# A change to a kernel

A Trainium2 kernel in raw Bass. Each change is traced through the code before it is run; then its result is given, and at the end why.

## The inputs

The reference program's inputs, by name, type and shape:

~~~text
x: float32 [4, 1024, 256]
cond_1024: float32 [4, 256]
ctx_1024: float32 [4, 77, 256]
mask_BxS2_bf1: bool [4, 77]
mask_SxS_bk0: bool [1024, 1024]
L0_xcond_adaLN_W: float32 [256, 2304]
L0_xcond_adaLN_b: float32 [2304]
L0_xcond_norm1_w: float32 [256]
L0_xcond_qkv_W: float32 [256, 768]
L0_xcond_attn_out_W: float32 [256, 256]
L0_xcond_normc_w: float32 [256]
L0_xcond_cq_W: float32 [256, 256]
L0_xcond_ck_W: float32 [256, 256]
L0_xcond_cv_W: float32 [256, 256]
L0_xcond_co_W: float32 [256, 256]
L0_xcond_norm2_w: float32 [256]
L0_xcond_mlp_W1: float32 [256, 1024]
L0_xcond_mlp_b1: float32 [1024]
L0_xcond_mlp_W2: float32 [1024, 256]
L0_xcond_mlp_b2: float32 [256]
L1_xcond_ln_gamma: float32 [256]
L1_xcond_ln_beta: float32 [256]
L1_xcond_Wq: float32 [256, 256]
L1_xcond_Wk: float32 [256, 256]
L1_xcond_Wv: float32 [256, 256]
L1_xcond_router_W: float32 [768, 3]
L1_xcond_router_b: float32 [3]
L1_xcond_e_w1: float32 [3, 768, 512]
L1_xcond_e_b1: float32 [3, 512]
L1_xcond_e_w2: float32 [3, 512, 256]
L1_xcond_e_b2: float32 [3, 256]
L1_xcond_gate_w1: float32 [768, 256]
L1_xcond_gate_b1: float32 [256]
L1_xcond_gate_w2: float32 [256, 256]
L1_xcond_gate_b2: float32 [256]
L1_xcond_out_w: float32 [256, 256]
L1_xcond_out_b: float32 [256]
L2_xcond_W_mod: float32 [256, 1536]
L2_xcond_b_mod: float32 [1536]
L2_xcond_W_qkv: float32 [256, 768]
L2_xcond_b_qkv: float32 [768]
L2_xcond_W_proj: float32 [256, 256]
L2_xcond_b_proj: float32 [256]
L2_xcond_W_qc: float32 [256, 256]
L2_xcond_b_qc: float32 [256]
L2_xcond_W_kvc: float32 [256, 512]
L2_xcond_b_kvc: float32 [512]
L2_xcond_W_cproj: float32 [256, 256]
L2_xcond_b_cproj: float32 [256]
L2_xcond_W_mlp1: float32 [256, 1024]
L2_xcond_b_mlp1: float32 [1024]
L2_xcond_W_mlp2: float32 [1024, 256]
L2_xcond_b_mlp2: float32 [256]
L3_xcond_Wq: float32 [256, 256]
L3_xcond_bq: float32 [256]
L3_xcond_Wkv: float32 [256, 512]
L3_xcond_bkv: float32 [512]
L3_xcond_Wp: float32 [256, 256]
L3_xcond_bp: float32 [256]
L3_xcond_Wss_q: float32 [256, 512]
L3_xcond_bss_q: float32 [512]
L3_xcond_Wss_kv: float32 [256, 512]
L3_xcond_bss_kv: float32 [512]
~~~

## The kernel

This version passes the check below. Parts that the changes do not touch are left out, as marked.

~~~python
from contextlib import ExitStack
import numpy as np
import concourse.bass as bass
from concourse import mybir
F32 = mybir.dt.float32
BF16 = mybir.dt.bfloat16
FP8 = mybir.dt.float8e4
U8 = mybir.dt.uint8
ALU = mybir.AluOpType
ACT = mybir.ActivationFunctionType
AX = mybir.AxisListType
P = 128
NB, SEQ, D = 4, 1024, 256
NT = SEQ // P
KT = D // P
H, HD = 16, 16
HG = 4
NG = H // HG
HALF = 512
NH = SEQ // HALF
# ... lines 21 to 26 left out
ROPE_N = SEQ // 2
# ... lines 28 to 34 left out
LIVE = 2
LIVE_W = NT // LIVE
PACE, PACE_FEW = 0.84, 0.8
MASKED = -float(2 ** 100)
MOD0, MOD2, MODQ, MODK = 0, 9 * D, 15 * D, 17 * D
MODN = 19 * D
# ... lines 41 to 49 stand in the diff
        ctx.enter_context(nc.allow_non_contiguous_dma(reason="vectors by feature, a few hundred elements each"))
        def sb(name, shape, dt=F32):
            return ctx.enter_context(nc.sbuf_tensor(name, shape, dt))
        def sem(name):
            return ctx.enter_context(nc.semaphore(name))
        X = sb("x_tok", [P, NB * NT, D])
        XN = sb("xn_tok", [P, NT, D])
        XT = sb("x_T", [P, KT, SEQ])
        BIG = sb("big", [P, 16384])
        PR = sb("probs", [P, 2, HG, SEQ])
        V = sb("v_self", [P, NT, H, 32])
        W = sb("weights", [P, 4096])
        MM = sb("mask_T", [P, NT, SEQ], FP8)
        VG = sb("v_group", [P, NT, HG, 32])
        OT = sb("o_T", [P, SEQ])
# ... lines 65 to 69 left out
        ident = sb("ident", [P, P])
        identb = sb("ident_b", [P, P], BF16)
# ... lines 72 to 77 left out
        ST = sb("bn_stats", [P, NT, 6])
        MV = sb("mean_var", [P, NT, 2])
        RS = sb("rstd", [P, NT])
        MHALF = sb("minus_half", [P, NT])
        NMP = sb("max_halves", [P, HG, NT, NH])
# ... lines 83 to 87 left out
        condT = sb("cond_T", [P, KT, NB])
        csT = sb("silu_cond_T", [P, KT, NB])
        A1 = sb("l1_scores_w", [P, KT, NB, NC + E3])
        V1T = sb("l1_v_T", [P, KT, NB, NC])
        NMK = sb("ring_marks", [P, 2])
        AKV = sb("l3_kv_scale", [P, KT, NB])
# ... lines 94 to 100 stand in the diff
        bigb = BIG[:, :].bitcast(BF16)
        QS = bigb[:, 0:16384].rearrange("p (h n) -> p h n", h=H)
        KS = bigb[:, 16384:32768].rearrange("p (h n) -> p h n", h=H)
# ... lines 104 to 119 left out
        xnf = XN[:, :, :].rearrange("p a b -> p (a b)")
        COS, SIN = xnf[:, 0:ROPE_N], xnf[:, ROPE_N:2 * ROPE_N]
# ... lines 122 to 129 left out
        CXT = xnf[:, 0:3 * KT * CTX].rearrange("p (v k n) -> p v k n", v=3, k=KT)
# ... lines 131 to 135 left out
        KCF = BIG[:, 0:3072].rearrange("p (l k b n) -> p l k b n", l=3, k=KT, b=NB)
        KCR = BIG[:, 3072:6144].rearrange("p (l k b n) -> p l k b n", l=3, k=KT, b=NB)
        KCP = BIG[:, 6144:10752].bitcast(BF16).rearrange("p (a l k b n) -> p a l k b n", a=3, l=3, k=KT, b=NB)
# ... lines 139 to 145 stand in the diff
        MRZ = NMT[0:NB, 0:64].bitcast(BF16)
        FEW_T, FEW_D, FEW_Q = NMP[:, 0], NMP[:, 1, :, 0], NMP[:, 2, 0, 0:1]
        FEW = NMP[0:1, 3, 0, 0:1].bitcast(mybir.dt.int32)
# ... lines 149 to 162 left out
        mmf = MM[:, :, :].rearrange("p a b -> p (a b)").bitcast(F32)
# ... lines 164 to 181 left out
        QKd = nc.dram_tensor("qk_parts", [3, 2 * D, SEQ], BF16, kind="Internal").ap()
        KCd = nc.dram_tensor("kc_parts", [3, 3, D, NB * P], BF16, kind="Internal").ap()
        VCd = nc.dram_tensor("vc_rows", [3, NB, P, H * 32], F32, kind="Internal").ap()
        MODd = nc.dram_tensor("mod_rows", [NB, MODN], F32, kind="Internal").ap()
        MKd = nc.dram_tensor("mask_rows", [2, NB, P], BF16, kind="Internal").ap()
        def sems(prefix, names):
            return [sem(prefix + n) for n in names.split()]
        x_in, cond_in, modw_in, ctx_in, l1w_in, const_in, small_in = sems("", "x_in cond_in mod_w_in ctx_in l1_w_in const_in small_in")
        mask_in, maskrow_in, kc_out, vc_out, mod_out, mrow_out = sems("", "mask_in mask_row_in kc_out vc_out mod_out mask_row_out")
        pe_prep, dve_prep, pool_prep, act_prep, pool_go = sems("", "pe_prep dve_prep pool_prep act_prep ctx_mean_var")
        w_in = [sem(f"w_in{l}") for l in range(4)]
        ln_st, ln_mv, ln_ep, ln_rs, ln_norm, ln_tp, ln_xt_a, ln_xt_d = sems("ln_", "stats mean_var eps rstd rows turned xT_act xT_dve")
        qk_ps, qk_t, qk_f, qk_h, qk_r, qk_m, qk_l, qk_out, cq_out = sems("qk_", "ps products full high rest middle low out cross_out")
        cs_in, krow_in, cst_a, cst_b = sems("", "cos_sin_in const_rows_in cross_stack0_in cross_stack1_in")
        stack_in = [sem(f"stack_in{g}") for g in range(NG)]
        v_ps, v_sb, vg_in, ring_full, ring_free = sems("", "v_ps v_rows v_group_in ring_full ring_free")
        nm_done, nmt_sb, nm_p1, nm_p2, nm_p3, nm_p4, nm_in = sems("nm_", "done turned high rest middle low in")
        st_full, ex_done, pv_done, acc_out, rec_done, at_done = sems("", "scores_T_full exp_done pv_done acc_out recip_done att_rows")
        c_full, c_free, c_nmT, c_nmt, c_p1, c_p2, c_p3, c_p4, c_nm_in = sems("c_", "max_full max_free nm_turned nm_sb nm_high nm_rest nm_middle nm_low nm_in")
        c_st, c_ex, c_pv, c_acc, c_tp, c_rec, c_at, kc_in = sems("c_", "scores_full exp_done pv_done acc_out turned recip att_rows kc_in")
        o_tp, o_xt_a, o_xt_d, o_ps, o_done = sems("o_", "turned xT_act xT_dve ps added")
        gate_in, bias_in, wg_done, bg_done, biased = sems("", "gate_in bias_in w_gated bias_gated biased")
        mg_in, mw_in, m_ps, m_h, m_ops, m_done, m_w2g, m_bg, m_biased = sems("m_", "gate_in w_in ps hidden out_ps added w2_gated bias_gated biased")
        v_zero, v_one, few_own = sems("", "v_zeroed v_ones few_differences")
        (e_v1b, e_ve, e_vesb, e_sc, e_mx, e_mxs, e_rl, e_px, e_sr, e_pxn, e_pt, e_ptsb, e_rt, e_r1, e_r2, e_r3, e_rex, e_r4, e_r5, e_rp, e_rpt, e_rptsb, e_hps, e_hsb, e_ops,
         e_ho, e_rot, e_rx_a, e_rx_d, e_fin, e_tg, e_yg, e_fd, e_pro, e_prd) = sems(
            "e_", "v_batch ve_ps ve_sb scores max max_scaled logits exp recip probs_n turned turned_sb router r_sum r_max r_shift r_exp r_den r_recip r_probs r_turned r_turned_sb "
# ... lines 209 to 224 stand in the diff
            return ap.rearrange("(c p) -> p c", p=P)
        def rowsview(ap):
            return ap.rearrange("(k p) m -> p k m", p=P)
# ... lines 228 to 232 left out
        def norm(l, b, i):
            return {0: 3 * b, 1: b + 12, 2: 3 * b + 16, 3: b + 28}[l] + i
# ... lines 235 to 238 left out
        def outs(l, b, i):
            return {0: 2 * b, 2: 2 * b + 8, 3: b + 16}[l] + i
# ... lines 241 to 248 left out
        def biases(l, b, i):
            return {2: 2 * b, 3: b + 8}[l] + i
        def key_tiles(few):
            return list(range(NT - LIVE, NT)) if few else list(range(NT))
# ... lines 253 to 258 left out
        def ring_order(few, with_max, with_tail):
            units = max_uses(few) if with_max else []
            at = min(len(units), 3 if few else 8)
# ... lines 262 to 293 left out
                return s * RINGN + PRO
            return s * RINGN + PRO + (BODY - 2) + (g - 1) * BODY
        @block.sync
# ... lines 297 to 302 stand in the diff
            sp.dma_start(MWB[:, :, MODK:MODN], rowsview(io[L3 + "Wss_kv"])).then_inc(modw_in, 16)
            for a, z, n in ((MOD0, MOD2, L0 + "adaLN_b"), (MOD2, MODQ, L2 + "b_mod"), (MODQ, MODK, L3 + "bss_q"), (MODK, MODN, L3 + "bss_kv")):
                sp.dma_start(MBIAS[:, a:z], bcast(io[n], NB)).then_inc(modw_in, 16)
# ... lines 306 to 314 left out
            sp.dma_start(MRU, io["cross_mask"]).then_inc(maskrow_in, 16)
# ... lines 316 to 323 left out
            for b in range(NB):
                sp.dma_start(X[:, b * NT:(b + 1) * NT, :], io["x"][b].rearrange("(t p) d -> p t d", p=P)).then_inc(x_in, 16)
# ... lines 326 to 328 left out
            sp.wait_ge(dve_prep, at(DVE_PREP, "mod_b"))
            sp.dma_start(MODd, MROW).then_inc(mod_out, 16)
            sp.wait_ge(dve_prep, at(DVE_PREP, "kc_parts"))
            for a in range(3):
                for l in range(3):
                    sp.dma_start(KCd[a, l].rearrange("(k p) n -> p k n", p=P), KCP[:, a, l].rearrange("p k b n -> p k (b n)")).then_inc(kc_out, 16)
            for l in range(3):
                sp.wait_ge(dve_prep, at(DVE_PREP, f"vc_{l}"))
                sp.dma_start(VCd[l].rearrange("b p n -> p b n"), VCS.rearrange("p b h d -> p b (h d)")).then_inc(vc_out, 16)
# ... lines 338 to 347 stand in the diff
            sp.wait_ge(mrow_out, 2 * 16)
            sp.wait_ge(pe_prep, len(PE_PREP))
            sp.wait_ge(dve_prep, len(DVE_PREP))
            def load_gate(l, b, chunk, dst, done):
                base = {0: MOD0, 2: MOD2}[l]
                sp.dma_start(dst[:, :], MODd[bass.ds(b, 1), base + chunk * D:base + (chunk + 1) * D].broadcast_to([P, D])).then_inc(done, 16)
            def self_dma(l, b):
                s, n = selfs(l, b), norm(l, b, 0)
# ... lines 356 to 380 left out
            def cross_dma(l, b):
# ... lines 382 to 389 left out
                for r in range(6):
                    sp.dma_start(KC[r * HD:(r + 1) * HD, :, :], KCd[K_PARTS[r], li][:, bass.ts(b, P)].rearrange("(h d) n -> d h n", d=HD)).then_inc(kc_in, 16)
                sp.dma_start(KC[MASK_ROW:MASK_ROW + 1, :, :], MKd[0 if l == 0 else 1, bass.ds(b, 1), :].rearrange("a (c n) -> a c n", c=1).broadcast_to([1, H, P])).then_inc(kc_in, 16)
                sp.dma_start(KC[MAX_ROW:ROWS, :, :], io["k_rows"][1:4, 0:H * P].rearrange("r (h n) -> r h n", h=H)).then_inc(kc_in, 16)
                sp.dma_start(VC[:, :, :], VCd[li, bass.ds(b, 1)].rearrange("a p (h d) -> p (a h) d", h=H)).then_inc(kc_in, 16)
# ... lines 395 to 438 left out
            with sp.Fori(0, NB) as b:
                cross_dma(3, b)
                sp.wait_ge(o_done, outs(3, b, 0) * 4 + 4)
                sp.dma_start(io["y"][bass.ds(b, 1)].rearrange("a (t p) d -> p (a t) d", p=P), X[:, bass.ts(b, NT), :]).then_inc(y_out, 16)
            sp.wait_ge(y_out, 16 * NB)
        @block.tensor
        def _(pe):
            def mm(out, lhsT, rhs, first=True, last=True):
                return pe.matmul(out, lhsT, rhs, start=first, stop=last)
            pe.wait_ge(cond_in, 16)
            pe.wait_ge(const_in, 16)
# ... lines 450 to 455 stand in the diff
            for i in range(10):
                if i == 5:
                    pe.wait_ge(dve_prep, at(DVE_PREP, "mod_a"))
                lo, hi = mod_chunks[i]
                for kt in range(KT):
                    last = mm(PS[0:NB, 1 + i % 5, 0:hi - lo], (condT if hi <= MOD2 else csT)[:, kt, :], MWB[:, kt, lo:hi], kt == 0, kt == 1)
                if i in (4, 9):
                    last.then_inc(pe_prep, 1)
            pe.wait_ge(dve_prep, at(DVE_PREP, "mod_b"))
            for c in range(MODN // P):
                last = pe.transpose(PS[:, 0, c * NB:(c + 1) * NB], MROW[:, c * P:(c + 1) * P], ident[0:NB, 0:NB])
            last.then_inc(pe_prep, 1)
            pe.wait_ge(dve_prep, at(DVE_PREP, "ctx_rows"))
            for v in range(3):
                for kt in range(KT):
                    for b in range(NB):
                        last = pe.transpose(PS[:, 1 + v * KT + kt, b * NC:(b + 1) * NC], CTK[:, v, b, kt * P:(kt + 1) * P], ident[0:NC, 0:NC])
            last.then_inc(pe_prep, 1)
            pe.wait_ge(dve_prep, at(DVE_PREP, "ctx_T"))
            for l in range(3):
                for m in range(KT):
                    for kt in range(KT):
                        last = mm(PS[:, 1 + l * KT + m, 0:CTX], KCW[:, l, kt, m * P:(m + 1) * P], CXT[:, l, kt, :], kt == 0, kt == 1)
            last.then_inc(pe_prep, 1)
            pe.wait_ge(dve_prep, at(DVE_PREP, "kc"))
            pe.wait_ge(l1w_in, 7 * 16)
            for i, w in enumerate((W1K, W1V)):
                for m in range(KT):
                    for kt in range(KT):
                        last = mm(PS[:, 1 + i * KT + m, 0:CTX], w[:, kt, m * P:(m + 1) * P], CXT[:, 0, kt, :], kt == 0, kt == 1)
            last.then_inc(pe_prep, 1)
            for m in range(KT):
                for kt in range(KT):
                    last = pe.transpose(PS[:, 5, (m * KT + kt) * P:(m * KT + kt + 1) * P], W1Q[:, kt, m * P:(m + 1) * P], ident[:, :])
            last.then_inc(pe_prep, 1)
            pe.wait_ge(dve_prep, at(DVE_PREP, "wq_T"))
            for m in range(KT):
                for kt in range(KT):
                    last = mm(PS[:, 6 + m, 0:CTX], W1QT[:, kt, m * P:(m + 1) * P], K1T[:, kt, :], kt == 0, kt == 1)
            last.then_inc(pe_prep, 1)
            pe.wait_ge(dve_prep, at(DVE_PREP, "l1_kv"))
            for l in range(3):
                if l:
                    pe.wait_ge(dve_prep, at(DVE_PREP, f"vc_{l - 1}"))
                for b in range(NB):
# ... lines 501 to 514 stand in the diff
                    pe.wait_ge(ln_norm, n * 8 + t + 1)
                    for ft in range(KT):
                        last = pe.transpose(PS[:, ft * 2 + t // 4, (t % 4) * P:(t % 4 + 1) * P], XN[:, t, ft * P:(ft + 1) * P], ident[:, :])
                    if t % 4 == 3:
                        last.then_inc(ln_tp, 1)
            def project_pe(n, tiles, free, f0):
                for i, (w, col, rot) in enumerate(tiles):
                    for hf in range(NH):
# ... lines 523 to 529 left out
                        for kt in range(KT):
                            last = mm(PS[:, bank, :], w[:, kt, col:col + P], XT[:, kt, hf * HALF:(hf + 1) * HALF], kt == 0, kt == 1)
                        if rot is not None:
                            for kt in range(KT):
                                last = mm(PS[:, bank + 1, :], Wrot[:, kt, rot:rot + P], XT[:, kt, hf * HALF:(hf + 1) * HALF], kt == 0, kt == 1)
                        last.then_inc(qk_ps, 1)
            def self_pe(l, b):
                s, n = selfs(l, b), norm(l, b, 0)
                tiles = [(Wqkv, m * P + a * D, (m * P + a * D) if l == 0 else None) for m in range(KT) for a in range(2)]
                project_pe(n, tiles, qk_t if l == 0 else qk_f, 8 * b if l == 0 else qsteps(l, b, 0))
                for t in range(NT):
                    for kt in range(KT):
                        last = mm(PS[:, t // 2, (t % 2) * D:(t % 2 + 1) * D], XT[:, kt, t * P:(t + 1) * P], Wqkv[:, kt, 2 * D:3 * D], kt == 0, kt == 1)
# ... lines 543 to 553 left out
            def attend_pe(l, s, few):
# ... lines 555 to 566 left out
                def ring_op(op, ring, g):
# ... lines 568 to 570 left out
                    elif op[0] == "nm":
                        pe.wait_ge(nm_done, s * NG + g + 1)
                        pe.transpose(PS[0:HG * NT, 0, 0:P], NMG[:, :], ident[:, :]).then_inc(ring_full, 2)
# ... lines 574 to 660 left out
            def cross_pe(l, b):
# ... lines 662 to 675 left out
                pe.transpose(PS[:, 0, 0:P], NM[:, :, :].rearrange("p h t -> p (h t)"), ident[:, :]).then_inc(c_nmT, 1)
# ... lines 677 to 734 left out
            pe.wait_ge(pool_prep, POOL_WROT)
# ... lines 736 to 749 left out
            def layer1_pe(b):
# ... lines 751 to 777 left out
                def hidden(q, w, col):
# ... lines 779 to 783 left out
                    mm(PS[:, 4 + q % 4, :], VE[:, col:col + P], PT[0:NC, hf * HALF:(hf + 1) * HALF], False, True).then_inc(e_hps, 1)
# ... lines 785 to 815 left out
                for i in range(4):
# ... lines 817 to 821 left out
                    for t in (2 * i, 2 * i + 1):
                        c0 = (t % 2) * D
                        for kt in range(KT):
                            mm(PS[:, 4 + (i % 2) * 2, c0:c0 + D], XT[:, kt, t * P:(t + 1) * P], OW[:, kt, :], kt == 0, False)
                        mm(PS[:, 4 + (i % 2) * 2, c0:c0 + D], PTR[:, t * P:(t + 1) * P], B2O, False, True)
                        for kt in range(KT):
                            mm(PS[:, 5 + (i % 2) * 2, c0:c0 + D], GT[:, kt, t * P:(t + 1) * P], GW2[:, kt, :], kt == 0, False)
                        last = mm(PS[:, 5 + (i % 2) * 2, c0:c0 + D], ONE, GB2, False, True)
# ... lines 830 to 836 left out
            with pe.Fori(0, NB) as b:
                norm_pe(norm(3, b, 0))
# ... lines 839 to 841 left out
        def _(dve):
            def step(ins, name):
                ins.then_inc(dve_prep, 1)
                assert done.append(name) is None and DVE_PREP[len(done) - 1] == name, name
            def wait(name):
                dve.wait_ge(dve_prep, at(DVE_PREP, name))
            done = []
            dve.memset(CRS[:, :, :], 0.0)
            dve.memset(MRZ, 0.0)
# ... lines 851 to 856 stand in the diff
                    dve.wait_ge(pe_prep, at(PE_PREP, "mod_a" if i == 0 else "mod_b"))
                last = dve.tensor_tensor(MROW[:, lo:hi], PS[0:NB, 1 + i % 5, 0:hi - lo], MBIAS[:, lo:hi], ALU.add)
                if i in (4, 9):
                    step(last, "mod_a" if i == 4 else "mod_b")
            dve.wait_ge(pe_prep, at(PE_PREP, "mod_T"))
            step(dve.tensor_copy(MODC[:, :, :], PS[:, 0, 0:MODN // P * NB].rearrange("p (c b) -> p c b", b=NB)), "mod_T")
            dve.wait_ge(small_in, 15 * 16)
            wait("mod_T")
            for n, scale, shift in ((0, MOD0 + D, MOD0), (1, MOD0 + 4 * D, MOD0 + 3 * D), (2, MOD0 + 7 * D, MOD0 + 6 * D), (3, None, None),
                                    (4, MOD2 + D, MOD2), (5, None, None), (6, MOD2 + 4 * D, MOD2 + 3 * D), (7, MODQ, MODQ + D)):
                for kt in range(KT):
                    A, B = AB[:, n, kt, 0, :], AB[:, n, kt, 1, :]
                    if n < 3:
                        dve.tensor_scalar(A, MODC[:, scale // P + kt, :], 1.0, LNW[:, n, kt:kt + 1], ALU.add, ALU.mult)
                    elif n == 3:
                        dve.tensor_scalar(A, MODC[:, 0, :], 0.0, LNW[:, 3, kt:kt + 1], ALU.mult, ALU.add)
                    elif n == 5:
                        dve.memset(A, 1.0)
                    else:
                        dve.tensor_scalar(A, MODC[:, scale // P + kt, :], 1.0, None, ALU.add)
                    if n == 3:
                        last = dve.tensor_scalar(B, MODC[:, 0, :], 0.0, LNW[:, 4, kt:kt + 1], ALU.mult, ALU.add)
# ... lines 879 to 882 left out
            step(last, "ab")
            dve.wait_ge(ctx_in, 5 * 16)
            for b in range(NB):
                last = dve.bn_stats(CST[:, b, :], CTK[:, 0, b, :])
            step(last, "ctx_stats")
            wait("ctx_stats")
# ... lines 889 to 892 left out
            dve.wait_ge(pool_prep, POOL_CTX)
# ... lines 894 to 897 left out
            dve.wait_ge(pe_prep, at(PE_PREP, "ctx_T"))
# ... lines 899 to 905 left out
            dve.wait_ge(pe_prep, at(PE_PREP, "kc"))
            dve.wait_ge(pool_prep, POOL_ZERO)
# ... lines 908 to 915 left out
            wait("kc")
            full, rest = BIG[:, 0:3072], BIG[:, 3072:6144]
            part = [BIG[:, 6144 + a * 1536:6144 + (a + 1) * 1536].bitcast(BF16) for a in range(3)]
            step(dve.tensor_copy(part[0], full), "kc_high")
            wait("kc_high")
            step(dve.tensor_tensor(rest, full, part[0], ALU.subtract), "kc_rest")
            wait("kc_rest")
            step(dve.tensor_copy(part[1], rest), "kc_middle")
            wait("kc_middle")
            step(dve.tensor_tensor(part[2], rest, part[1], ALU.subtract), "kc_parts")
            dve.wait_ge(pe_prep, at(PE_PREP, "l1_kv"))
# ... lines 927 to 929 left out
            step(last, "l1_kv")
            dve.wait_ge(pe_prep, at(PE_PREP, "wq_T"))
            step(dve.tensor_copy(W1QT.rearrange("p k m -> p (k m)"), PS[:, 5, :]), "wq_T")
            dve.wait_ge(pe_prep, at(PE_PREP, "l1_a"))
            for m in range(KT):
                last = dve.tensor_copy(A1[:, m, :, 0:NC], PS[:, 6 + m, 0:CTX].rearrange("p (b n) -> p b n", b=NB))
            step(last, "l1_a")
            for l in range(3):
                dve.wait_ge(pe_prep, at(PE_PREP, f"vc_{l}"))
                if l:
                    dve.wait_ge(vc_out, l * 16)
                for b in range(NB):
# ... lines 942 to 944 left out
                    else:
                        last = dve.tensor_tensor(VCS[0:NC, b, :, 0:HD], src, (BV, BV3)[l - 1][0:NC, :].rearrange("p (h d) -> p h d", h=H), ALU.add)
                step(last, f"vc_{l}")
            dve.wait_ge(maskrow_in, 16)
            dve.memset(MRF[:, NC:P], 0.0)
            step(dve.tensor_copy(MRF[:, 0:NC], MRU), "mask_row_f")
# ... lines 951 to 987 stand in the diff
                    last = dve.bn_aggr(MV[:, t, :], ST[:, t, :])
                last.then_inc(ln_mv, 1)
                dve.wait_ge(ln_rs, n + 1)
                for t in range(NT):
                    dve.tensor_scalar(XN[:, t, :], x[:, t, :], MV[:, t, 0:1], RS[:, t:t + 1], ALU.subtract, ALU.mult).then_inc(ln_norm, 1)
                for hf in range(NH):
                    dve.wait_ge(ln_tp, n * 2 + hf + 1)
                    dve.tensor_scalar(XT[:, 1, hf * HALF:(hf + 1) * HALF], PS[:, 2 + hf, :], AB[:, ln, 1, 0, bass.ds(b, 1)], AB[:, ln, 1, 1, bass.ds(b, 1)],
                                      ALU.mult, ALU.add).then_inc(ln_xt_d, 1)
            def parts_dve(q0, st, steps):
                if 1 <= st <= steps:
# ... lines 999 to 1002 left out
                    dve.tensor_tensor(RR[:, k % 2, :], FR[:, k % 2, :], QKP[:, 0, k // 2, (k % 2) * HALF:(k % 2 + 1) * HALF], ALU.subtract).then_inc(qk_r, 1)
                if 2 <= st <= steps + 1:
                    k = st - 2
                    dve.wait_ge(qk_m, q0 + k + 1)
                    dve.tensor_tensor(QKP[:, 2, k // 2, (k % 2) * HALF:(k % 2 + 1) * HALF], RR[:, k % 2, :], QKP[:, 1, k // 2, (k % 2) * HALF:(k % 2 + 1) * HALF],
                                      ALU.subtract).then_inc(qk_l, 1)
            def self_dve(l, b):
# ... lines 1010 to 1012 left out
                for st in range(10):
                    if l == 0 and st < 8:
# ... lines 1015 to 1018 left out
                        dve.tensor_tensor(T12[:, 0, :], PS[:, bank, :], COS, ALU.mult)
                        dve.tensor_tensor(T12[:, 1, :], PS[:, bank + 1, :], SIN, ALU.mult).then_inc(qk_t, 1)
                        dve.wait_ge(qk_t, b * 8 + st + 1)
                        dve.tensor_tensor(FR[:, st % 2, :], T12[:, 0, :], T12[:, 1, :], ALU.add).then_inc(qk_f, 1)
# ... lines 1023 to 1039 left out
            def attend_dve(s, few):
                def ring_op(op, ring, g):
# ... lines 1042 to 1058 left out
                    else:
# ... lines 1060 to 1064 left out
                        for t in range(NT):
                            src = PS[:, t // 4, :].rearrange("p (t j m) -> p t j m", t=4, j=HG)
                            last = dve.tensor_tensor(XN[:, t, bass.ts(g, HG * HD)].rearrange("p (j d) -> p j d", j=HG), src[:, t % 4, :, 0:HD],
                                                     REC[:, t, :].rearrange("p (j a) -> p j a", a=1).broadcast_to([P, HG, HD]), ALU.mult)
# ... lines 1069 to 1078 left out
                for op in max_uses(few) + [("nm",)]:
                    ring_op(op, ring, 0)
                run(0, True, False)
                with dve.Fori(1, NG - 1) as g:
# ... lines 1083 to 1089 stand in the diff
                    dve.tensor_copy(XT[:, 1, hf * HALF:(hf + 1) * HALF], PS[:, 2 + hf, :]).then_inc(o_xt_d, 1)
                if biased_i is not None:
                    dve.wait_ge(biased, biased_i + 1)
                for k in range(4):
# ... lines 1094 to 1099 stand in the diff
                    parts_dve(q0, st, 4)
                for r in range(32):
                    g, qt = r // 8, r % 8
                    dve.wait_ge(c_full, c * 32 + r + 1)
                    dve.tensor_reduce(NM[:, g * HG:(g + 1) * HG, qt], PS[:, r % 2, 0:HG * NC].rearrange("p (j n) -> p j n", j=HG), AX.X, ALU.max, negate=True).then_inc(c_free, 1)
                dve.wait_ge(c_nmT, c + 1)
                dve.tensor_copy(NMT[:, :], PS[:, 0, 0:P]).then_inc(c_nmt, 1)
                for g in range(NG):
# ... lines 1108 to 1116 left out
                    for t in range(NT):
                        src = PS[:, t // 4, :].rearrange("p (t j m) -> p t j m", t=4, j=HG)
                        last = dve.tensor_tensor(XN[:, t, g * HG * HD:(g + 1) * HG * HD].rearrange("p (j d) -> p j d", j=HG), src[:, t % 4, :, 0:HD],
                                                 REC[:, t, :].rearrange("p (j a) -> p j a", a=1).broadcast_to([P, HG, HD]), ALU.mult)
                        if t % 4 == 3:
                            last.then_inc(c_at, 1)
            def mlp_dve(l, b):
                m_ = mlps(l, b)
                dve.wait_ge(m_biased, m_ + 1)
                for k in range(4):
                    dve.wait_ge(m_ops, m_ * 4 + k + 1)
                    x = X[:, bass.ds(b * NT + 2 * k, 2), :].rearrange("p a d -> p (a d)")
                    dve.tensor_tensor(x, PS[:, k, :], x, ALU.add).then_inc(m_done, 1)
            def layer02_dve(l, b, x_sem, x_val):
# ... lines 1131 to 1140 stand in the diff
                layer02_dve(0, b, x_in, NB * 16)
            dve.wait_ge(w_in[1], (E3 * 5 + 8) * 16)
            dve.memset(ONE, 1.0).then_inc(e_prd, 1)
            dve.wait_ge(e_pro, 1)
            dve.tensor_tensor(ANC, PS[:, 4, 0:14 * NB].rearrange("p (m b) -> p m b", m=14), ANB.rearrange("p (m a) -> p m a", a=1).broadcast_to([P, 14, NB]), ALU.add).then_inc(e_prd, 1)
            dve.tensor_tensor(RAC, PS[:, 5, 0:16].rearrange("p (b e) -> p b e", e=4)[:, :, 0:E3], RB.rearrange("p (a e) -> p a e", a=1).broadcast_to([P, NB, E3]), ALU.add).then_inc(e_prd, 1)
            dve.tensor_tensor(B2O, PS[0:E3, 6, 0:D], OBB, ALU.add).then_inc(e_prd, 1)
            dve.wait_ge(e_prd, 4)
            def layer1_dve(b):
                n = norm(1, b, 0)
                dve.tensor_copy(V1B, V1T[:, :, bass.ds(b, 1), :].rearrange("p k a n -> p k (a n)")).then_inc(e_v1b, 1)
                norm_dve(n, b, 3, m_done, 4 * NB)
                dve.wait_ge(e_sc, b + 1)
                for i in range(2):
                    ps = PS[:, i, 0:320].rearrange("p (t n) -> p t n", n=80)
                    dve.tensor_tensor(RL[:, i * 4:(i + 1) * 4, :], ps[:, :, NC:NC + E3], RAC[:, bass.ds(b, 1), :].broadcast_to([P, 4, E3]), ALU.add).then_inc(e_rl, 1)
                    dve.tensor_reduce(NX1[:, i * 4:(i + 1) * 4], ps[:, :, 0:NC], AX.X, ALU.max, negate=True).then_inc(e_mx, 1)
                dve.wait_ge(e_mx, b * 2 + 2)
                dve.tensor_scalar(SR1, NX1, SCALE1, None, ALU.mult).then_inc(e_mxs, 1)
# ... lines 1160 to 1162 left out
                dve.tensor_tensor(PX[:, :, 0:NC], PX[:, :, 0:NC], NX1.rearrange("p (t a) -> p t a", a=1).broadcast_to([P, NT, NC]), ALU.mult).then_inc(e_pxn, 1)
                dve.wait_ge(e_rt, b + 1)
                dve.wait_ge(e_rl, b * 2 + 2)
                dve.tensor_tensor(RL, PS[:, 0, 0:NT * 4].rearrange("p (t e) -> p t e", e=4)[:, :, 0:E3], RL, ALU.add).then_inc(e_r1, 1)
                dve.wait_ge(e_r1, b + 1)
                dve.tensor_reduce(RM, RL, AX.X, ALU.max, negate=True).then_inc(e_r2, 1)
                dve.wait_ge(e_r2, b + 1)
                bc = RM.rearrange("p (t a) -> p t a", a=1).broadcast_to([P, NT, E3])
                dve.tensor_tensor(RL, RL, bc, ALU.add).then_inc(e_r3, 1)
                dve.wait_ge(e_rex, b + 1)
                dve.tensor_reduce(RM, RP, AX.X, ALU.add).then_inc(e_r4, 1)
# ... lines 1174 to 1176 left out
                dve.tensor_tensor(RP, RP, SX1.rearrange("p (t a) -> p t a", a=1).broadcast_to([P, NT, E3]), ALU.mult).then_inc(e_rp, 1)
                dve.wait_ge(e_rpt, b + 1)
                dve.tensor_copy(PTR.rearrange("p (a n) -> p a n", a=2), PS[0:E3, 0:2, :]).then_inc(e_rptsb, 1)
                for e in range(E3):
                    for t in range(NT):
                        o = e * NT + t
                        dve.wait_ge(e_ops, b * 24 + o + 1)
                        if e == 0:
                            dve.tensor_scalar(ROU[:, t, :], PS[:, o % 4, 0:D], RP[:, t, 0:1], None, ALU.mult).then_inc(e_ho, 1)
                        else:
                            dve.wait_ge(e_ho, b * 24 + o - NT + 1)
                            dve.scalar_tensor_tensor(ROU[:, t, :], PS[:, o % 4, 0:D], RP[:, t, e:e + 1], ROU[:, t, :], ALU.mult, ALU.add).then_inc(e_ho, 1)
                for hf in range(NH):
                    dve.wait_ge(e_rot, b * 2 + hf + 1)
                    dve.tensor_copy(XT[:, 1, hf * HALF:(hf + 1) * HALF], PS[:, 2 + hf, :]).then_inc(e_rx_d, 1)
                for i in range(4):
# ... lines 1193 to 1195 left out
                    dve.scalar_tensor_tensor(YG[:, i % 2, :], TG[:, i % 2, :], 1.0, PS[:, 4 + (i % 2) * 2, :], ALU.add, ALU.mult).then_inc(e_yg, 1)
                    dve.wait_ge(e_yg, b * 4 + i + 1)
                    x = X[:, bass.ds(b * NT + 2 * i, 2), :].rearrange("p a d -> p (a d)")
                    dve.scalar_tensor_tensor(x, YG[:, i % 2, :], 0.5, x, ALU.mult, ALU.add).then_inc(e_fd, 1)
# ... lines 1200 to 1203 left out
            dve.memset(V[:, :, :, HD:HD + 1], 1.0).then_inc(v_one, 1)
            with dve.Fori(0, NB) as b:
                layer02_dve(2, b, e_fd, 4 * NB)
# ... lines 1207 to 1213 stand in the diff
                return act.activation(out, in_, ACT.Copy)
            act.wait_ge(dve_prep, at(DVE_PREP, "cond_T"))
            act.activation(csT[:, :, :], condT[:, :, :], ACT.Silu).then_inc(act_prep, 1)
            def norm_act(n, b, ln):
                for hf in range(NH):
                    act.wait_ge(ln_tp, n * 2 + hf + 1)
                    settle(act)
                    act.activation(XT[:, 0, hf * HALF:(hf + 1) * HALF], PS[:, hf, :], ACT.Identity, bias=AB[:, ln, 0, 1, bass.ds(b, 1)],
                                   scale=AB[:, ln, 0, 0, bass.ds(b, 1)]).then_inc(ln_xt_a, 1)
            def parts_act(q0, steps, bias):
                for st in range(steps + 1):
                    if st < steps:
                        k = st
                        if bias is None:
# ... lines 1228 to 1234 left out
                        copy(QKP[:, 0, k // 2, (k % 2) * HALF:(k % 2 + 1) * HALF], FR[:, k % 2, :]).then_inc(qk_h, 1)
                    if st >= 1:
                        k = st - 1
                        act.wait_ge(qk_r, q0 + k + 1)
                        copy(QKP[:, 1, k // 2, (k % 2) * HALF:(k % 2 + 1) * HALF], RR[:, k % 2, :]).then_inc(qk_m, 1)
# ... lines 1240 to 1268 left out
            def out_act(l, b, i):
                o = outs(l, b, i)
                for hf in range(NH):
                    act.wait_ge(o_tp, o * 2 + hf + 1)
                    copy(XT[:, 0, hf * HALF:(hf + 1) * HALF], PS[:, hf, :]).then_inc(o_xt_a, 1)
# ... lines 1274 to 1282 left out
            def mlp_act(l, b):
                m_ = mlps(l, b)
                for i in range(MT_ * NH):
                    m, hf = i // 2, i % 2
                    act.wait_ge(m_ps, m_ * 16 + i + 1)
                    act.activation(HT[:, m, hf * HALF:(hf + 1) * HALF], PS[:, 4 + i % 4, :], ACT.Gelu_apprx_tanh, bias=B1[:, 0 if l == 0 else 1, m:m + 1]).then_inc(m_h, 1)
# ... lines 1289 to 1297 left out
            act.wait_ge(dve_prep, len(DVE_PREP))
# ... lines 1299 to 1302 left out
            def layer1_act(b):
# ... lines 1304 to 1316 left out
                for q in range(28):
# ... lines 1318 to 1325 left out
                    act.activation(dst, PS[:, 4 + q % 4, :], ACT.Silu, bias=ANC[:, m, bass.ds(b, 1)]).then_inc(e_hsb, 1)
                for hf in range(NH):
                    act.wait_ge(e_rot, b * 2 + hf + 1)
                    copy(XT[:, 0, hf * HALF:(hf + 1) * HALF], PS[:, hf, :]).then_inc(e_rx_a, 1)
# ... lines 1330 to 1344 left out
        def _(pool):
            pool.wait_ge(const_in, 16)
            pool.tensor_copy(identb[:, :], ident[:, :])
            pool.tensor_scalar(bigI[:, :], ident[:, :], MASKED, 0.0, ALU.mult, ALU.add).then_inc(pool_prep, 1)
            pool.wait_ge(dve_prep, at(DVE_PREP, "mod_T"))
            pool.tensor_scalar(AKV[:, :, :], MODC[:, MODK // P:MODK // P + KT, :], 1.0, 0.0, ALU.add, ALU.add).then_inc(pool_prep, 1)
# ... lines 1351 to 1356 left out
            last.then_inc(pool_prep, 1)
            pool.wait_ge(pool_go, 1)
            for v, eps in enumerate((1e-6, 1e-5)):
                pool.tensor_scalar(CRS[:, v, :], CMV[:, :, 1], eps, 0.0, ALU.add, ALU.add).then_inc(pool_prep, 1)
            pool.wait_ge(pool_prep, 5)
            for v in range(2):
                pool.tensor_tensor(CRS[:, v, :], CRS[:, v, :], MHALF[0:NC, 0:NB], ALU.pow).then_inc(pool_prep, 1)
            pool.wait_ge(dve_prep, at(DVE_PREP, "mod_b"))
            pool.memset(BIG[:, 0:3072], 0.0)
            pool.memset(VCS, 0.0).then_inc(pool_prep, 1)
            pool.wait_ge(pool_prep, 8)
            pool.memset(VCS[0:NC, :, :, HD:HD + 1], 1.0).then_inc(pool_prep, 1)
            pool.wait_ge(pe_prep, at(PE_PREP, "ctx_T"))
            pool.memset(V[:, :, :, :], 0.0).then_inc(v_zero, 1)
            def norm_pool(n, ln):
                pool.wait_ge(ln_mv, n + 1)
                settle(pool)
                pool.tensor_scalar(NHLF[:, :], MV[:, :, 1], LN_EPS[ln], 0.0, ALU.add, ALU.add).then_inc(ln_ep, 1)
                pool.wait_ge(ln_ep, n + 1)
                settle(pool)
                pool.tensor_tensor(RS[:, :], NHLF[:, :], MHALF[:, :], ALU.pow).then_inc(ln_rs, 1)
            def add_bias(b, n, bias, done):
# ... lines 1379 to 1381 left out
                pool.tensor_tensor(x, x, bias[:, :].rearrange("p (a d) -> p a d", a=1).broadcast_to([P, NT, D]), ALU.add).then_inc(done, 1)
            def gate_weights(gi, w):
                pool.wait_ge(gate_in, (gi + 1) * 16)
                settle(pool)
                pool.tensor_tensor(WG[:, :, :], w, GATE[:, :].rearrange("p (a d) -> p a d", a=1).broadcast_to([P, KT, D]), ALU.mult).then_inc(wg_done, 1)
            def max_parts(src, rows, waits, base, first, p1, p2, p3, p4):
                pool.wait_ge(first, base + 1)
# ... lines 1389 to 1392 left out
                pool.tensor_tensor(NMR[0:rows, :], src[0:rows, :], NMB[0:rows, 0, :], ALU.subtract).then_inc(p2, 1)
# ... lines 1394 to 1398 left out
                pool.tensor_tensor(NMB[0:rows, 2, :], NMR[0:rows, :], NMB[0:rows, 1, :], ALU.subtract).then_inc(p4, 1)
            def self_pool(l, b):
                s, n = selfs(l, b), norm(l, b, 0)
                gate_weights(gates(l, b, 0), Wo)
                if l == 2:
                    pool.wait_ge(bias_in, (biases(l, b, 0) + 1) * 16)
                    settle(pool)
                    pool.tensor_tensor(BIASB[:, :], BIASB[:, :], GATE[:, :], ALU.mult).then_inc(bg_done, 1)
                    pool.wait_ge(bg_done, b + 1)
                    add_bias(b, n, BIASB, biased)
                def group(g, peeled0=False):
# ... lines 1410 to 1414 left out
                    pool.tensor_copy(VG[:, :, :, :].rearrange("p t j d -> p t (j d)"), V[:, :, bass.ds(g * HG, HG), :].rearrange("p t j d -> p t (j d)")).then_inc(vg_in, 1)
# ... lines 1416 to 1431 left out
            def mlp_pool(l, b):
# ... lines 1433 to 1435 left out
                pool.tensor_tensor(BIASM[:, :], BIASM[:, :], GATEM[:, :], ALU.mult).then_inc(m_bg, 1)
                pool.wait_ge(mw_in, (m_ + 1) * 32)
                settle(pool)
                pool.tensor_tensor(W2, W2, GATEM[:, :].rearrange("p (a d) -> p a d", a=1).broadcast_to([P, MT_, D]), ALU.mult).then_inc(m_w2g, 1)
# ... lines 1440 to 1448 left out
            pool.wait_ge(dve_prep, len(DVE_PREP))
# ... lines 1450 to 1485 left out
    io = {n: nc.dram_tensor(f"in_{n}", a.shape, mybir.dt.from_np(a.dtype), kind="ExternalInput").ap() for n, a in arrays.items()}
# ... lines 1487 to 1490 left out
~~~

## The check

Each version is built for the chip and then run in the instruction-level simulator with its race detector on. The run must end, and the outputs must be finite and agree with the reference within bounds. A version can fail by a data race, a semaphore race, a deadlock, NaN or inf, wrong values, a read of memory that it has not written, or a refusal by the build. The simulator fills memory that was never written with NaN and refuses most reads of bytes that still belong to an earlier tile.

## Change 1, to the kernel above

~~~diff
--- before.py
+++ after.py
@@ -41,9 +41,10 @@
 LN_EPS = [1e-5, 1e-5, 1e-5, 1e-5, 1e-6, 1e-6, 1e-6, 1e-5]
 POOL_IDENT, POOL_AKV, POOL_WROT, POOL_CTX, POOL_ZERO = 1, 2, 3, 7, 9
 MASK_TILES = [f"mask_{t}" for t in range(NT)]
-PE_PREP = ["cond_T", "mod_a", "mod_b", "mod_T", "ctx_T", "kc", "l1_kv", "wq_T", "l1_a", "vc_0", "vc_1", "vc_2"] + MASK_TILES + ["few_sum"]
-DVE_PREP = ["zeros", "cond_T", "mod_a", "mod_b", "mod_T", "ab", "ctx_stats", "ctx_rows", "ctx_T", "kc", "kc_high", "kc_rest", "kc_middle", "kc_parts",
-            "l1_kv", "wq_T", "l1_a", "vc_0", "vc_1", "vc_2", "mask_row_f", "mask_row"] + [m for t in range(NT) for m in (f"mask_bf_{t}", f"mask_{t}")] + ["few_rows", "few", "v_ones"]
+PE_PREP = ["cond_T"] + MASK_TILES + ["few_sum", "mod_a", "mod_b", "mod_T", "ctx_T", "kc", "l1_kv", "wq_T", "l1_a", "vc_0", "vc_1", "vc_2"]
+DVE_PREP = (["zeros", "cond_T"] + [m for t in range(NT) for m in (f"mask_bf_{t}", f"mask_{t}")]
+            + ["few_rows", "few", "mod_a", "mod_b", "mod_T", "ab", "ctx_stats", "ctx_rows", "ctx_T", "kc", "kc_high", "kc_rest", "kc_middle", "kc_parts",
+               "l1_kv", "wq_T", "l1_a", "vc_0", "vc_1", "vc_2", "mask_row_f", "mask_row", "v_ones"])
 def pixart_kernel(nc, io):
     ctx = ExitStack()
     with ctx:
@@ -94,7 +95,7 @@
         NMG = sb("group_max", [P, HG * NT])
         CST = sb("ctx_stats", [NC, NB, 6])
         CMV = sb("ctx_mean_var", [NC, NB, 2])
-        MARK = sb("settled", [1, 136], BF16)
+        MARK = sb("settled", [P, 136], BF16)
         CRS = sb("ctx_rstd", [NC, 2, NB])
         PS = ctx.enter_context(nc.psum_tensor("ps", [P, 8, HALF], F32))
         PSB = PS[:, :, :].bitcast(BF16)
@@ -139,7 +140,7 @@
         VCS = BIG[:, 10752:12800].rearrange("p (b h d) -> p b h d", b=NB, h=H)
         K1T = OT[:, 0:KT * CTX].rearrange("p (k n) -> p k n", k=KT)
         MKB = WG[:, :, :].rearrange("p a b -> p (a b)").bitcast(BF16)[:, 0:SEQ]
-        MKU = VG[:, :, :, :].rearrange("p a b c -> p (a b c)").bitcast(U8)[:, 0:SEQ]
+        MKU = xnf.bitcast(U8).rearrange("p (t n) -> p t n", t=NT)
         MRU = GATE[0:NB, 0:32].bitcast(U8)[:, 0:NC]
         MRF = BIASB[0:NB, 0:P]
         MRB = NMR[0:NB, 0:64].bitcast(BF16)
@@ -209,16 +210,17 @@
             "hidden_ps hidden out_ps mixed mix_turned mixT_act mixT_dve fin_ps tanh gated added anchors_ps anchors")
         y_out = sem("y_out")
         mod_chunks = [(a, min(a + HALF, z)) for lo, z in ((MOD0, MOD2), (MOD2, MODQ), (MODQ, MODK), (MODK, MODN)) for a in range(lo, z, HALF)]
-        places = []
+        places = [0, 0, 0]
         def settle(eng):
-            places.append(eng)
-            own = MARK[:, len(places) - 1:len(places)]
+            e = 0 if eng is nc.scalar else 1 if eng is nc.vector else 2
+            own, one = MARK[32 * e:32 * e + 1, places[e]:places[e] + 1], ident[32 * e:32 * e + 1, 0:1]
+            places[e] += 1
             if eng is nc.scalar:
-                eng.activation(own, ident[0:1, 0:1], ACT.Copy)
+                eng.activation(own, one, ACT.Copy)
             elif eng is nc.vector:
                 eng.memset(own, 0.0)
             else:
-                eng.tensor_tensor(own, ident[0:1, 0:1], ident[0:1, 0:1], ALU.add)
+                eng.tensor_tensor(own, one, one, ALU.add)
         def at(names, name):
             return names.index(name) + 1
         def colview(ap):
@@ -297,6 +299,8 @@
         def _(sp):
             sp.dma_start(condR, io["cond_1024"]).then_inc(cond_in, 16)
             sp.dma_start(ident[:, :], io["ident"]).then_inc(const_in, 16)
+            for t in range(0, NT, 4):
+                sp.dma_start(MKU[:, t:t + 4, :], io["self_mask"][t * P:(t + 4) * P, :].rearrange("(t p) k -> p t k", p=P)).then_inc(mask_in, 16)
             sp.dma_start(MWB[:, :, MOD0:MOD2], rowsview(io[L0 + "adaLN_W"])).then_inc(modw_in, 16)
             sp.dma_start(MWB[:, :, MOD2:MODQ], rowsview(io[L2 + "W_mod"])).then_inc(modw_in, 16)
             sp.dma_start(MWB[:, :, MODQ:MODK], rowsview(io[L3 + "Wss_q"])).then_inc(modw_in, 16)
@@ -338,10 +342,6 @@
             sp.wait_ge(dve_prep, at(DVE_PREP, "mask_row"))
             sp.dma_start(MKd[0], MRB).then_inc(mrow_out, 16)
             sp.dma_start(MKd[1], MRZ).then_inc(mrow_out, 16)
-            for t in range(NT):
-                if t:
-                    sp.wait_ge(dve_prep, at(DVE_PREP, f"mask_bf_{t - 1}"))
-                sp.dma_start(MKU, io["self_mask"][t * P:(t + 1) * P, :]).then_inc(mask_in, 16)
             sp.wait_ge(mod_out, 16)
             sp.wait_ge(kc_out, 9 * 16)
             sp.wait_ge(vc_out, 3 * 16)
@@ -450,6 +450,15 @@
             for kt in range(KT):
                 last = pe.transpose(PS[:, 0, kt * NB:(kt + 1) * NB], condR[:, kt * P:(kt + 1) * P], ident[0:NB, 0:NB])
             last.then_inc(pe_prep, 1)
+            for t in range(NT):
+                pe.wait_ge(dve_prep, at(DVE_PREP, f"mask_bf_{t}"))
+                if t == 0:
+                    pe.wait_ge(pool_prep, POOL_IDENT)
+                for k in range(NT):
+                    last = pe.transpose(PSB[:, 4 + (t % 2) * 2 + k // 4, (k % 4) * P:(k % 4 + 1) * P], MKB[:, k * P:(k + 1) * P], identb[:, :])
+                last.then_inc(pe_prep, 1)
+            pe.wait_ge(dve_prep, at(DVE_PREP, "few_rows"))
+            mm(PS[0:1, 7, 0:1], FEW_Q, MHALF[:, 0:1]).then_inc(pe_prep, 1)
             pe.wait_ge(modw_in, 8 * 16)
             pe.wait_ge(dve_prep, at(DVE_PREP, "cond_T"))
             pe.wait_ge(act_prep, 1)
@@ -501,14 +510,6 @@
                     for kt in range(KT):
                         last = mm(PS[0:NC, 1 + b // 2, (b % 2) * D:(b % 2 + 1) * D], CXT[:, l, kt, b * NC:(b + 1) * NC], KCW[:, l, kt, D:2 * D], kt == 0, kt == 1)
                 last.then_inc(pe_prep, 1)
-            for t in range(NT):
-                pe.wait_ge(dve_prep, at(DVE_PREP, f"mask_bf_{t}"))
-                for k in range(NT):
-                    last = pe.transpose(PSB[:, 4 + (t % 2) * 2 + k // 4, (k % 4) * P:(k % 4 + 1) * P], MKB[:, k * P:(k + 1) * P], identb[:, :])
-                last.then_inc(pe_prep, 1)
-            pe.wait_ge(dve_prep, at(DVE_PREP, "few_rows"))
-            mm(PS[0:1, 0, 0:1], FEW_Q, MHALF[:, 0:1]).then_inc(pe_prep, 1)
-            pe.wait_ge(dve_prep, at(DVE_PREP, "few"))
             few_pe = pe.value_load(FEW)
             def norm_pe(n):
                 for t in range(NT):
@@ -851,6 +852,25 @@
             step(dve.memset(MHALF[:, :], -0.5), "zeros")
             dve.wait_ge(pe_prep, at(PE_PREP, "cond_T"))
             step(dve.tensor_copy(condT[:, :, :], PS[:, 0, 0:KT * NB].rearrange("p (k b) -> p k b", k=KT)), "cond_T")
+            for t in range(NT):
+                dve.wait_ge(mask_in, (t // 4 + 1) * 16)
+                if t:
+                    dve.wait_ge(pe_prep, at(PE_PREP, f"mask_{t - 1}"))
+                    wait(f"mask_{t - 1}")
+                step(dve.tensor_scalar(MKB, MKU[:, t, :], -1.0, 1.0, ALU.mult, ALU.add), f"mask_bf_{t}")
+                wait(f"mask_bf_{t}")
+                dve.tensor_reduce(FEW_T[:, t, 0:1], MKB[:, 0:(NT - LIVE) * P], AX.X, ALU.min)
+                dve.tensor_reduce(FEW_T[:, t, 1:2], MKB[:, (NT - LIVE) * P:], AX.X, ALU.min)
+                dve.wait_ge(pe_prep, at(PE_PREP, f"mask_{t}"))
+                for i in range(2):
+                    last = dve.tensor_copy(MM[:, i * 4:(i + 1) * 4, t * P:(t + 1) * P], PSB[:, 4 + (t % 2) * 2 + i, 0:HALF].rearrange("p (k q) -> p k q", q=P), saturate=False)
+                step(last, f"mask_{t}")
+            wait(f"mask_{NT - 1}")
+            dve.tensor_tensor(FEW_D, FEW_T[:, :, 0], FEW_T[:, :, 1], ALU.subtract).then_inc(few_own, 1)
+            dve.wait_ge(few_own, 1)
+            step(dve.tensor_reduce(FEW_Q, FEW_D, AX.X, ALU.min), "few_rows")
+            dve.wait_ge(pe_prep, at(PE_PREP, "few_sum"))
+            step(dve.tensor_scalar(FEW, PS[0:1, 7, 0:1], -2.0, 1.0 - P, ALU.mult, ALU.add), "few")
             dve.wait_ge(modw_in, 8 * 16)
             for i, (lo, hi) in enumerate(mod_chunks):
                 if i in (0, 5):
@@ -951,37 +971,18 @@
             wait("mask_row_f")
             dve.tensor_scalar(MRB, MRF, 1.0, -MASKED, ALU.subtract, ALU.mult)
             step(dve.memset(MRZ[:, NC:P], MASKED), "mask_row")
-            for t in range(NT):
-                dve.wait_ge(mask_in, (t + 1) * 16)
-                if t:
-                    dve.wait_ge(pe_prep, at(PE_PREP, f"mask_{t - 1}"))
-                    wait(f"mask_{t - 1}")
-                step(dve.tensor_scalar(MKB, MKU, -1.0, 1.0, ALU.mult, ALU.add), f"mask_bf_{t}")
-                wait(f"mask_bf_{t}")
-                dve.tensor_reduce(FEW_T[:, t, 0:1], MKB[:, 0:(NT - LIVE) * P], AX.X, ALU.min)
-                dve.tensor_reduce(FEW_T[:, t, 1:2], MKB[:, (NT - LIVE) * P:], AX.X, ALU.min)
-                dve.wait_ge(pe_prep, at(PE_PREP, f"mask_{t}"))
-                for i in range(2):
-                    last = dve.tensor_copy(MM[:, i * 4:(i + 1) * 4, t * P:(t + 1) * P], PSB[:, 4 + (t % 2) * 2 + i, 0:HALF].rearrange("p (k q) -> p k q", q=P), saturate=False)
-                step(last, f"mask_{t}")
-            wait(f"mask_{NT - 1}")
-            dve.tensor_tensor(FEW_D, FEW_T[:, :, 0], FEW_T[:, :, 1], ALU.subtract).then_inc(few_own, 1)
-            dve.wait_ge(few_own, 1)
-            step(dve.tensor_reduce(FEW_Q, FEW_D, AX.X, ALU.min), "few_rows")
-            dve.wait_ge(pe_prep, at(PE_PREP, "few_sum"))
-            step(dve.tensor_scalar(FEW, PS[0:1, 0, 0:1], -2.0, 1.0 - P, ALU.mult, ALU.add), "few")
-            wait("few")
-            few_dve = dve.value_load(FEW)
             dve.wait_ge(v_zero, 1)
             step(dve.memset(V[:, :, :, HD:HD + 1], 1.0), "v_ones")
             assert len(done) == len(DVE_PREP)
+            few_dve = dve.value_load(FEW)
             def norm_dve(n, b, ln, x_sem, x_val):
-                dve.wait_ge(x_sem, x_val)
-                settle(dve)
                 x = X[:, bass.ts(b, NT), :]
-                for t in range(NT):
-                    last = dve.bn_stats(ST[:, t, :], x[:, t, :])
-                last.then_inc(ln_st, 1)
+                if x_sem is not None:
+                    dve.wait_ge(x_sem, x_val)
+                    settle(dve)
+                    for t in range(NT):
+                        last = dve.bn_stats(ST[:, t, :], x[:, t, :])
+                    last.then_inc(ln_st, 1)
                 dve.wait_ge(ln_st, n + 1)
                 settle(dve)
                 for t in range(NT):
@@ -1083,7 +1084,7 @@
                     run(g, True, True)
                 run(NG - 1, False, True)
                 ring_op(("tail",), Ring(ring_at(s, NG - 1) + 2, few), NG - 1)
-            def out_dve(l, b, i, biased_i):
+            def out_dve(l, b, i, biased_i, stats=True):
                 o = outs(l, b, i)
                 for hf in range(NH):
                     dve.wait_ge(o_tp, o * 2 + hf + 1)
@@ -1094,6 +1095,16 @@
                     dve.wait_ge(o_ps, o * 4 + k + 1)
                     x = X[:, bass.ds(b * NT + 2 * k, 2), :].rearrange("p a d -> p (a d)")
                     dve.tensor_tensor(x, PS[:, 4 + k, :], x, ALU.add).then_inc(o_done, 1)
+                    if stats and k:
+                        pair_stats(o, b, k - 1)
+                if stats:
+                    pair_stats(o, b, 3).then_inc(ln_st, 1)
+            def pair_stats(o, b, k):
+                dve.wait_ge(o_done, o * 4 + k + 1)
+                settle(dve)
+                for t in (2 * k, 2 * k + 1):
+                    last = dve.bn_stats(ST[:, t, :], X[:, bass.ds(b * NT + t, 1), :].rearrange("p a d -> p (a d)"))
+                return last
             def cross_dve(l, b):
                 c, q0 = crosses(l, b), qsteps(l, b, 0 if l == 3 else 1)
                 for st in range(6):
@@ -1131,10 +1142,10 @@
                 norm_dve(norm(l, b, 0), b, 0 if l == 0 else 4, x_sem, x_val)
                 self_dve(l, b)
                 out_dve(l, b, 0, biases(l, b, 0) if l == 2 else None)
-                norm_dve(norm(l, b, 1), b, 1 if l == 0 else 5, o_done, outs(l, b, 0) * 4 + 4)
+                norm_dve(norm(l, b, 1), b, 1 if l == 0 else 5, None, None)
                 cross_dve(l, b)
                 out_dve(l, b, 1, biases(l, b, 1) if l == 2 else None)
-                norm_dve(norm(l, b, 2), b, 2 if l == 0 else 6, o_done, outs(l, b, 1) * 4 + 4)
+                norm_dve(norm(l, b, 2), b, 2 if l == 0 else 6, None, None)
                 mlp_dve(l, b)
             dve.wait_ge(dve_prep, len(DVE_PREP))
             with dve.Fori(0, NB) as b:
@@ -1207,7 +1218,7 @@
             with dve.Fori(0, NB) as b:
                 norm_dve(norm(3, b, 0), b, 7, m_done, 8 * NB)
                 cross_dve(3, b)
-                out_dve(3, b, 0, biases(3, b, 0))
+                out_dve(3, b, 0, biases(3, b, 0), stats=False)
         @block.scalar
         def _(act):
             def copy(out, in_):
~~~

### Trace

1. The hunks in order.
 a. `PE_PREP` and `DVE_PREP`: mask names and few names move to just after `cond_T`; `v_ones` stays last.
 b. `MARK` grows from `[1, 136]` to `[P, 136]` BF16.
 c. `MKU` moves from `VG` (one 1024-byte tile) to all of `xnf` as U8 `[P, 8, 1024]`.
 d. `settle` uses partition 0, 32 or 64 by engine, with a column counter per engine.
 e. The sync queue: two `self_mask` DMAs near the start, both incrementing `mask_in`; eight gated ones removed.
 f. Tensor: mask transposes (banks 4-7) and the few matmul (now bank 7) move ahead of `mod_a`; the wait for `few` goes.
 g. Vector: the mask block moves to after `cond_T`, with new `mask_in` thresholds; the wait for `few` goes.
 h. `norm_dve` may skip the stats; `out_dve` gains `stats` and `pair_stats`; callers pass `None` or `stats=False`.

2. Names against issue order. Tensor now increments `pe_prep` for cond_T (1), mask_0..mask_7 (2..9), few_sum (10), mod_a (11), then the old order. The list is `["cond_T"] + MASK_TILES + ["few_sum", "mod_a", ...]`, the same. Vector steps zeros, cond_T, (mask_bf_t, mask_t) for eight t, giving 18, then few_rows 19, few 20, mod_a 21, and at the end mask_row, v_ones. The list agrees, so the assert in `step` holds. Every named wait elsewhere goes through `at`, so its number follows the list.

3. Does the early mask block deadlock? Vector's `mask_bf_0` needs `mask_in`, whose DMA has no wait before it. Tensor's first mask transposes need `mask_bf_0` and `pool_prep` 1; Pool makes that after `const_in` alone. Vector then waits for `mask_0` on `pe_prep`, which tensor supplies. For t = 4, `mask_bf_4` follows `mask_3` on both sides; for t = 7 likewise. `few_sum` waits for `few_rows`, which waits for `mask_7` and for vector's own `few_own`. No cycle appears.

4. PSUM banks. Tile t uses banks 4 and 5 when t is even, 6 and 7 when odd. Tile 2 reuses 4 and 5; `mask_bf_2` was issued after vector waited for `mask_1`, which follows the copies of tile 0. Tile 7 uses 6 and 7. The few matmul writes bank 7 after `few_rows`, itself behind `wait("mask_7")`, so the copies out of bank 7 have ended. The `mod_a` matmuls use banks 1 to 5; banks 4 and 5 were last read for tile 6. Vector may read bank 7 for `few` while these run, but no bank is shared. The first later printed write of bank 7 is `l1_a`, whose tensor wait for `wq_T` is later than `few`. This closes.

5. The removed waits for `few`. Does tensor load `FEW` before it is written? Before `few_pe = pe.value_load(FEW)` tensor has waited for `vc_1`, a higher `dve_prep` count than `few` (20). Vector has its own `wait("mod_T")`, also higher, before `few_dve`. Vector is strict FIFO and its increments fire on completion, so the write is behind both loads.

6. `identb`, `MHALF` and `FEW_Q` at their earlier reads. `identb` is written on Pool before the instruction that posts `POOL_IDENT`, and tensor now waits for that. Pool's cores do not wait for each other, but the posted increment comes from a later instruction that every core must finish after its own share of `identb`. `MHALF` is step `zeros`, below `few_rows`. `FEW_Q` is step `few_rows` itself.

7. The new home of `MKU`. `XN` holds 8 × 256 × 4 = 8192 bytes per partition, exactly 8 × 1024 U8. `CXT` overlays it, but its `ctx_T` step comes after the mask loop on vector. COS and SIN also overlay it; their DMA is left out. Other prep views over `xnf`, `WG` (under `MKB`) or `mmf` (over `MM`) may stand in the lines left out, so a clash with the earlier mask work cannot be judged.

8. `settle`. Partitions 0, 32 and 64 are inside 128 and `ident` has all of them. Each engine's counter is no larger than the old common one, so 136 columns suffice if they did before. A tensor of fewer partitions already reserves its bytes on all 128, so `MARK` adds no space. Operands and output start in one quadrant on each engine.

9. `pair_stats`. For k = 1, 2, 3 it takes pair k-1 after waiting on `o_done` for that pair, and pair 3 follows with a wait for `o * 4 + 4`. Each call covers tiles 2k and 2k+1, so ST[0..7] is complete, and the single `ln_st` increment sits on the last one. Layer 0 norms are 3b, 3b+1, 3b+2; the first gets its increment in `norm_dve`, the other two from `out_dve`. For b = 1 that gives 4, 5, 6, matching `n + 1`. Layers 1 and 3 pass a semaphore, and layer 3 uses `stats=False`, so no surplus arises. Could the new stats overwrite `ST` while the prior `bn_aggr` still reads it? Pool starts `RS` after `ln_mv`, posted on the last aggregate, and vector waited for `ln_rs` before going on. This closes.

10. The `mask_in` semaphore. The two DMAs are issued by
`for t in range(0, NT, 4): sp.dma_start(MKU[:, t:t + 4, :], ...).then_inc(mask_in, 16)`
with nothing between them. The reader does `dve.wait_ge(mask_in, (t // 4 + 1) * 16)`: threshold 16 for t = 0..3, and 32 for t = 4..7. Is 16 a sign that the first DMA has landed? Both can be in flight from the start, and together they post 32. The total 16 can be reached by the first DMA's sixteen increments, by the second's, or by a mixture such as ten and six.

11. Does queue order rescue it? Both come from the sync queue. The Trainium skill, in DMA: Bandwidth & Descriptors, states that each of up to 16 engines posts its own +1, that completion is not FIFO per issuing engine, and that two DMAs in flight on one semaphore let a wait for the earlier one pass before all its data is there. So the order on the queue does not close this. Vector's `tensor_scalar(MKB, MKU[:, 0, :], ...)` may read tile 0 while some partitions are unwritten.

12. Did the removed version have the same exposure? It waited for `(t + 1) * 16`, but each later DMA was issued only after `sp.wait_ge(dve_prep, at(DVE_PREP, f"mask_bf_{t - 1}"))`, so one mask DMA was in flight at a time. That gate left with the block. Other streams issued together wait for totals: `modw_in` 8 * 16 and `mrow_out` 2 * 16. The threshold 32 for t = 4 is such a total and is sound; only the four trips with 16 are not.

13. Ranking. The threshold 16 is met very early, before any other new access, and its ambiguity is in the structure of the program on every schedule: two unordered increments can satisfy one wait. The unsynchronised read of `MKU` is its consequence, so a report as a data race or an unwritten read is second. The unseen overlays of step 7 are a lesser risk. The forecast is that the race detector stops the version on `mask_in` as a semaphore race.

Verdict before the run: it fails with a semaphore race (chance of passing: 12 in 100).

### Result

The version failed with a semaphore race.

~~~text
SemaphoreRace: DVE (I-9939) waits for semaphore $107 mask_in >= 16, which can be met by SP (I-54) (incremented it to 16) and also by SP (I-55) (incremented it to 32): on hardware the wait may pass after either.
~~~

## Trying a fix

Steps 10 to 13 found this. The message's DVE wait on `mask_in >= 16` serves tiles 0 to 3; SP's I-54 and I-55 are the two ungated mask DMAs. Waiting for the total of 32 is sound, keeps both loads early and needs no further semaphore.

~~~diff
--- before.py
+++ after.py
@@ -854,5 +854,5 @@
             step(dve.tensor_copy(condT[:, :, :], PS[:, 0, 0:KT * NB].rearrange("p (k b) -> p k b", k=KT)), "cond_T")
             for t in range(NT):
-                dve.wait_ge(mask_in, (t // 4 + 1) * 16)
+                dve.wait_ge(mask_in, 2 * 16)
                 if t:
                     dve.wait_ge(pe_prep, at(PE_PREP, f"mask_{t - 1}"))
~~~

Both DMAs must contribute their full 16 before the wait for 32 passes, so every tile of `MKU` has landed and no other increment can stand in. Neither DMA waits for vector, so no cycle arises. The remaining risk is a second fault in the left-out overlays of `xnf`, `WG` or `mmf` that the early stop hid; a pass is still the likelier end. Chance of passing: 76 in 100.

The patched version failed with a data race.

~~~text
RaceCondition: Serialization hazard (Pool instruction with Q7 core 0 reading SBUF partitions 64-79 then Pool instruction with Q7 core 4 reading SBUF partitions 64-79): the earlier instruction is Pool instruction #21 and engine Pool is only synchronized with Pool instructions through #20 when the current instruction issues; two Q7 cores both reading, or both writing, the same 16 SBUF partitions at the same time can corrupt data and hang the Pool engine (seen on trn2 hardware). Make the Pool engine wait for the earlier instruction's completion before it issues the current one.
Earlier instruction:
I-16411 :  PL TensorTensor wait:S[ln_mean_var]>=R[Pool_tmp_16408] out=[dt.bfloat16@settled_set+8704:[[136, 1], [1, 1]]] in=[dt.float32@ident_set+8192:[[128, 1], [1, 1]], dt.float32@ident_set+8192:[[128, 1], [1, 1]]] op=AluOpType.add 
Current instruction:
[cut]
~~~

### A second try, on top of the first

The `mask_in` race no longer shows; the first cure held, and a fault it hid appears. The earlier instruction, I-16411 (Pool's #21), is the `settle` add after the wait on `ln_mv` (`ln_mean_var`). Hunk d gives Pool e = 2, hence partition 64. Q7 cores count from the operand's start partition, so core 0 takes 64-79. The current instruction is cut; it is likely the `NHLF` add over `MV` from partition 0, where core 4 takes 64-79. Pool is synchronised only through #20. Step 8 checked quadrants and not cores. Pool's mark must start at partition 0, as its other printed operands do; then core 0 keeps 0-15. One change in `settle` mends every Pool call. Swapping the first and last numbers moves scalar to 64 and keeps separate partitions.

~~~diff
--- before.py
+++ after.py
@@ -213,5 +213,5 @@
         places = [0, 0, 0]
         def settle(eng):
-            e = 0 if eng is nc.scalar else 1 if eng is nc.vector else 2
+            e = 2 if eng is nc.scalar else 1 if eng is nc.vector else 0
             own, one = MARK[32 * e:32 * e + 1, places[e]:places[e] + 1], ident[32 * e:32 * e + 1, 0:1]
             places[e] += 1
~~~

Pool's mark and its neighbours then give partitions 0-15 to the same core 0, as before the change, so this hazard closes at every `settle` on Pool. Scalar and vector have no Q7 cores, and three disjoint partitions with separate counters bring no overlap or extra columns. The early mask block has evidently not stopped the run so far; what remains is a fault in later batches, in the merged statistics or in left-out code. Chance of passing: 83 in 100.

The patched version passed the check.

The run confirms that no reported fault remains in the patched version, which was not run on a chip. Moving Pool's mark to partition 0 cures the core hazard and keeps a partition per engine; scalar's move to 64 was not tested alone. The wait for 32 cures the semaphore race but adds order: tiles 0 to 3 no longer overlap the second mask DMA. Only the first four waits changed; the last four already waited for 32.

## Why change 1 failed

For the semaphore race, the message and the Trainium skill (DMA: Bandwidth & Descriptors) agree: engines post separate +1s, and neither DMA is ordered after the wait or after the other's increments. The gate on `mask_bf_{t - 1}` kept one mask DMA in flight before. Stale reads from this pattern have been seen on trn2, so a chip could convert `MKU` tiles that are not fully landed; not run here.

The second fault has another rule, from the second message; that consecutive Pool instructions are no barrier is also in the skill's GPSIMD Engine Reference. Consecutive Pool instructions are no barrier between Q7 cores, and in a Pool compute instruction the cores are counted from the operand's start partition. An operand that starts at 64 therefore gives one core partitions that another core serves in a neighbour that starts at 0 and covers those partitions too. Before the change `MARK` had one partition and `settle` read `ident[0:1, 0:1]`, so the marks began at 0 like Pool's other printed operands. By the message, a chip can corrupt data or hang the Pool engine.

The trace in hindsight. The forecast was right, by the real cause. Steps 10 to 12 decided it: thresholds 16 and 32, two ungated DMAs, and the lost `mask_bf` gate.

The trace missed the second fault. Step 8 checked columns, space and quadrants, but did not ask which Q7 core serves partition 64; the first report hid this.

Recounted, these hold: `few_rows` 19, `few` 20, `mod_a` 21; 8192 bytes in `XN`; `l1_a` as the next printed writer of bank 7; `ln_st` values 4, 5, 6 for b = 1.

The last words of step 5 put the order the wrong way round: the write of `FEW` comes before both loads, as the waits it names show.

Step 7 rested on left-out lines, and step 8 on the old column count being enough. The patched version keeps the early mask block and `MKU` in `xnf`, so the check found no clash there; a chip was not run.

To carry over. When gated DMAs are merged or hoisted so that several are in flight on one semaphore, check every wait below the total: a partial multiple of 16 does not say which DMA has landed. Use one semaphore per in-flight transfer, wait for the full total, or keep the later DMA ordered after the wait or after the increments that it counts. When a Pool operand moves to another start partition, also check which Q7 core serves each 16 partitions in the neighbouring Pool instructions.
